# A change to a kernel

A Trainium2 kernel in Tile for eight cores. Each change is traced through the code before it is run; then its result is given, and at the end why.

## The inputs

From the reference program:

~~~python
kernel_name = 'mk_flamingo_gated_d1_seqx_r4_7c1413'
~~~

The reference program's inputs, by name, type and shape, before any split over the cores:

~~~text
x: bfloat16 [4, 512, 512]
ctx_2048: bfloat16 [4, 512, 512]
mask_Bx1xS2_ff0: bfloat16 [4, 1, 512]
g_xattn: bfloat16 [1]
g_ffn: bfloat16 [1]
L0_ffn_router: bfloat16 [512, 8]
L0_ffn_w_up_gate: bfloat16 [8, 512, 704]
L0_ffn_w_down: bfloat16 [8, 352, 512]
L0_ffn_shared_w_up_gate: bfloat16 [512, 2816]
L0_ffn_shared_w_down: bfloat16 [1408, 512]
~~~

## The kernel

This version passes the check below. Lines that stand in the diff are not repeated here, as marked.

~~~python
import numpy as np
import ml_dtypes
import concourse.bass as bass
from concourse import mybir
from concourse.replica_groups import get_cc_xor_peer_info
BF = mybir.dt.bfloat16
F32 = mybir.dt.float32
ACT = mybir.ActivationFunctionType
OP = mybir.AluOpType
AX = mybir.AxisListType
GROUPS = [list(range(8))]
P = 128
D = 512
NE = 8
HID = 352
JS = 1408
CAP = 640
CH = 96
EPS_LN = 1e-5
EPS_Q = 1e-12
FP8_MAX = 448.0
def input_shard_spec():
    return {
        "x": (("core_a", "core_b"), "hbm", None),
        "ctx_2048": (("core_a", "core_b"), None, None),
        "mask_Bx1xS2_ff0": (("core_a", "core_b"), None, None),
    }
def _consts(nc):
    c = np.zeros((P, 128 * 3 + CH), dtype=np.float32)
    c[:, 0:128] = np.eye(P)
    c[:, 128:256] = np.triu(np.ones((P, P)), 1)
    c[:, 256:384] = 1.0
    c[:, 384:384 + CH] = np.arange(1, CH + 1)[None, :]
    cb = nc.inline_tensor(c.astype(ml_dtypes.bfloat16), name="const_bf")
    cf = nc.inline_tensor(np.eye(P, dtype=np.float32), name="const_f32")
    sel = np.zeros((8, 8, 128), dtype=np.float32)
    for p in range(8):
        sel[p, :p, :] = 1.0
    cs = nc.inline_tensor(sel.reshape(64, 128).astype(ml_dtypes.bfloat16), name="const_sel")
    return cb, cf, cs
def kernel(tc, ins, outs):
    nc = tc.nc
    V, S, G, T, Y = nc.vector, nc.scalar, nc.gpsimd, nc.tensor, nc.sync
    x_d = ins["x"].rearrange("b (t p) d -> p (b t) d", p=P)
    ctx_d = ins["ctx_2048"].rearrange("b (k p) d -> p (b k) d", p=P)
    bias_d = ins["mask_Bx1xS2_ff0"].rearrange("b o d -> (b o) d")
    router_d = ins["L0_ffn_router"].rearrange("(k p) e -> p k e", p=P)
    wug_d, wd_d = ins["L0_ffn_w_up_gate"], ins["L0_ffn_w_down"]
    swug_d, swd_d = ins["L0_ffn_shared_w_up_gate"], ins["L0_ffn_shared_w_down"]
    out_d = outs[0].rearrange("b s d -> (b s) d")
    cb_d, cf_d, cs_d = _consts(nc)
    def sync_dep(a, b):
        tc.add_manual_dep(
# ... lines 54 to 204 stand in the diff
                    for gu in range(2):
                        o = pu[:, (gu * 2 + i) * 128:(gu * 2 + i) * 128 + 128]
                        c0 = gu * JS + (m0 + i) * 128
                        for k in range(4):
                            T.matmul(o, swug[:, k, c0:c0 + 128], xT[:, t, k, :], start=(k == 0), stop=(k == 3))
                sg = rot.tile([P, 256], BF, name=f"sg{t}{m0}", tag="sg")
                S.activation(sg[:, 0:n * 128], pu[:, 0:n * 128], ACT.Silu)
# ... lines 212 to 342 stand in the diff
                    cc.wait_entry_barrier(synchronizes=[every[:]])
                    for k in range(1, 8):
                        pr = get_cc_xor_peer_info(arm.logical ^ k, k, node_id_4=arm.node_id_4)
# ... lines 346 to 351 stand in the diff
~~~

## The check

Each version is built for the chip and then run in the instruction-level simulator with its race detector on. The run must end, and the outputs must be finite and agree with the reference within bounds. A version can fail by a data race, a semaphore race, a deadlock, NaN or inf, wrong values, a read of memory that it has not written, or a refusal by the build. The simulator fills memory that was never written with NaN and refuses most reads of bytes that still belong to an earlier tile. Tile gives a tile its slot at its first write; tiles of one tag take their slots in the order in which the code first writes them, while other ready work may be reordered; a deadlock over slots is found when the kernel is built.

## Change 1, to the kernel above

~~~diff
--- before.py
+++ after.py
@@ -54,151 +54,173 @@
             a.ins, b.ins.name,
             mybir.DependencyInfo(mybir.DependencyClass.Sync, mybir.DependencyReason.DATA),
             reason="keep the DMA queue clear for the exchange")
+    EP, EA, EV, EG = mybir.EngineType.PE, mybir.EngineType.Activation, mybir.EngineType.DVE, mybir.EngineType.Pool
     with tc.sbuf_pool(name="wts", bufs=1) as wp, tc.sbuf_pool(name="sb", bufs=1) as sb, \
-            tc.sbuf_pool(name="rot", bufs=3) as rot, \
+            tc.sbuf_pool(name="rot", bufs=4) as rot, \
             tc.psum_pool(name="acc", bufs=1) as pacc, tc.psum_pool(name="mm", bufs=6) as pmm:
         def mm(name):
             return pmm.tile([P, 512], F32, name=name, tag="mm")
-        x = sb.tile([P, 2, D], BF, name="x")
-        Y.dma_start(out=x[:], in_=x_d)
-        gx = sb.tile([P, 2], BF, name="gx")
-        S.dma_start(out=gx[:, 0:1], in_=ins["g_xattn"][:].partition_broadcast(P))
-        S.dma_start(out=gx[:, 1:2], in_=ins["g_ffn"][:].partition_broadcast(P))
-        ctx = sb.tile([P, 4, D], BF, name="ctx")
-        Y.dma_start(out=ctx[:], in_=ctx_d)
-        bias = sb.tile([P, D], BF, name="bias")
-        S.dma_start(out=bias[:], in_=bias_d.flatten().partition_broadcast(P))
-        idf = sb.tile([P, P], F32, name="idf")
-        Y.dma_start(out=idf[:], in_=cf_d[:])
-        cb = sb.tile([P, 384 + CH], BF, name="cb")
-        Y.dma_start(out=cb[:], in_=cb_d[:])
-        idb, tri, ones, iota1 = cb[:, 0:128], cb[:, 128:256], cb[:, 256:384], cb[:, 384:384 + CH]
-        router = sb.tile([P, 4, NE], BF, name="router")
-        S.dma_start(out=router[:], in_=router_d)
-        pid = nc.sync.partition_id()
-        sel = sb.tile([8, P], BF, name="sel")
-        Y.dma_start(out=sel[:], in_=cs_d[bass.ds(pid * 8, 8), :])
-        swug = wp.tile([P, 4, 2 * JS], BF, name="swug")
-        swd = wp.tile([P, 11, D], BF, name="swd")
-        wug = wp.tile([P, 4, NE * 704 + 32], BF, name="wug")
-        wd = wp.tile([P, NE, 3, D], BF, name="wd")
-        swug_v = swug_d.rearrange("(k p) m -> p k m", p=P)
-        G.memset(wug[:, :, NE * 704:], 0.0)
-        def load_su(c):
-            return [Y.dma_start(out=swug[:, :, c * 704:(c + 1) * 704], in_=swug_v[:, :, c * 704:(c + 1) * 704])]
-        def load_sd():
-            return [Y.dma_start(out=swd[:], in_=swd_d.rearrange("(k p) d -> p k d", p=P))]
-        def load_e(e):
-            return [
-                Y.dma_start(out=wug[:, :, e * 704:(e + 1) * 704], in_=wug_d[e].rearrange("(k p) m -> p k m", p=P)),
-                Y.dma_start(out=wd[:, e, 0:2, :], in_=wd_d[e, 0:256, :].rearrange("(k p) d -> p k d", p=P)),
-                Y.dma_start(out=wd[0:96, e, 2, :], in_=wd_d[e, 256:352, :]),
-            ]
-        load_su(0)
-        tg = sb.tile([P, 2], F32, name="tg")
-        S.activation(tg[:], gx[:], ACT.Tanh)
-        epsb = sb.tile([P, 1], F32, name="epsb")
-        V.memset(epsb[:], EPS_LN)
-        wrm = sb.tile([P, 1], F32, name="wrm")
-        S.activation(wrm[:], tg[:, 0:1], ACT.Square)
-        st = sb.tile([P, 2, 6], F32, name="st")
-        mv = sb.tile([P, 2, 2], F32, name="mv")
-        for t in range(2):
-            V.bn_stats(st[:, t, :], x[:, t, :])
-            V.bn_aggr(mv[:, t, :], st[:, t, :])
-        rstd = sb.tile([P, 2], F32, name="rstd")
-        S.activation(rstd[:], mv[:, :, 1], ACT.Sqrt, bias=epsb[:])
-        V.reciprocal(rstd[:], rstd[:])
-        xn = sb.tile([P, 2, D], F32, name="xn")
-        for t in range(2):
-            V.tensor_scalar(xn[:, t, :], x[:, t, :], mv[:, t, 0:1], rstd[:, t:t + 1], op0=OP.subtract, op1=OP.mult)
-        mx = sb.tile([P, 2], F32, name="mx")
-        V.tensor_reduce(out=mx[:, 0:1], in_=xn[:], axis=AX.XY, op=OP.max, apply_absolute_value=True)
-        V.tensor_reduce(out=mx[:, 1:2], in_=ctx[:], axis=AX.XY, op=OP.max, apply_absolute_value=True)
-        mxa = sb.tile([P, 8, 2], F32, name="mxa")
-        with tc.collective(replica_groups=GROUPS, shared_outs=[mxa[:]], sems=1) as cc:
-            (recv,) = cc.sems
-            inc = cc.remote_dma_broadcast_einops(mxa[:], mx[:], remote_sem=recv, repeat="R p f -> S p R f")
-            trig1 = cc.last_trigger
-            cc.wait_inc(recv, inc, acquire=[mxa[:]])
-        for c in range(1, 4):
-            for d in load_su(c):
+        def tl(name, shape, dt=F32):
+            return sb.tile(shape, dt, name=name)
+        mxx, mxc, cnt = tl("mxx", [P, 1]), tl("mxc", [P, 1]), tl("cnt", [1, NE], BF)
+        axx, axc, cnta = tl("axx", [P, 8, 1]), tl("axc", [P, 8, 1]), tl("cnta", [8, NE], BF)
+        yo = tl("yo", [P, 2, 2, 256], BF)
+        every = tl("every", [P, 7, 2, 2, 256], BF)
+        with tc.collective(replica_groups=GROUPS, shared_outs=[axx[:], axc[:], cnta[:], every[:]], sems=7) as cc, \
+                tc.manual_schedule(engines={EP, EA, EV, EG}):
+            sems = list(cc.sems)
+            gx = tl("gx", [P, 2], BF)
+            S.dma_start(out=gx[:, 0:1], in_=ins["g_xattn"][:].partition_broadcast(P))
+            S.dma_start(out=gx[:, 1:2], in_=ins["g_ffn"][:].partition_broadcast(P))
+            x = tl("x", [P, 2, D], BF)
+            for t in range(2):
+                Y.dma_start(out=x[:, t, :], in_=x_d[:, t, :])
+            ctx = tl("ctx", [P, 4, D], BF)
+            for h in range(2):
+                Y.dma_start(out=ctx[:, 2 * h:2 * h + 2, :], in_=ctx_d[:, 2 * h:2 * h + 2, :])
+            idf = tl("idf", [P, P])
+            Y.dma_start(out=idf[:], in_=cf_d[:])
+            bias = tl("bias", [P, D], BF)
+            Y.dma_start(out=bias[:], in_=bias_d.flatten().partition_broadcast(P))
+            cb = tl("cb", [P, 384 + CH], BF)
+            Y.dma_start(out=cb[:], in_=cb_d[:])
+            idb, tri, ones, iota1 = cb[:, 0:128], cb[:, 128:256], cb[:, 256:384], cb[:, 384:384 + CH]
+            router = tl("router", [P, 4, NE], BF)
+            Y.dma_start(out=router[:], in_=router_d)
+            swug = wp.tile([P, 4, 2 * JS], BF, name="swug")
+            swd = wp.tile([P, 11, D], BF, name="swd")
+            wug = wp.tile([P, 4, NE * 704 + 32], BF, name="wug")
+            wd = wp.tile([P, NE, 3, D], BF, name="wd")
+            swug_v = swug_d.rearrange("(k p) m -> p k m", p=P)
+            G.memset(wug[:, :, NE * 704:], 0.0)
+            def load_su(a, b):
+                return [Y.dma_start(out=swug[:, :, a:b], in_=swug_v[:, :, a:b])]
+            def load_e(e):
+                return [
+                    Y.dma_start(out=wug[:, :, e * 704:(e + 1) * 704], in_=wug_d[e].rearrange("(k p) m -> p k m", p=P)),
+                    Y.dma_start(out=wd[:, e, 0:2, :], in_=wd_d[e, 0:256, :].rearrange("(k p) d -> p k d", p=P)),
+                    Y.dma_start(out=wd[0:96, e, 2, :], in_=wd_d[e, 256:352, :]),
+                ]
+            load_su(0, 384)
+            tg = tl("tg", [P, 2])
+            S.activation(tg[:], gx[:], ACT.Tanh)
+            epsb = tl("epsb", [P, 1])
+            V.memset(epsb[:], EPS_LN)
+            onesf = tl("onesf", [P, 1])
+            V.memset(onesf[:], 1.0)
+            onesf2 = tl("onesf2", [1, P])
+            V.memset(onesf2[:], 1.0)
+            st, mv, rstd, xn = tl("st", [P, 2, 6]), tl("mv", [P, 2, 2]), tl("rstd", [P, 2]), tl("xn", [P, 2, D])
+            pmx = tl("pmx", [P, 2])
+            am = tl("am", [1, 2])
+            for t in range(2):
+                V.bn_stats(st[:, t, :], x[:, t, :])
+                V.bn_aggr(mv[:, t, :], st[:, t, :])
+                S.activation(rstd[:, t:t + 1], mv[:, t, 1:2], ACT.Sqrt, bias=epsb[:])
+            for t in range(2):
+                V.reciprocal(rstd[:, t:t + 1], rstd[:, t:t + 1])
+                V.tensor_scalar(xn[:, t, :], x[:, t, :], mv[:, t, 0:1], rstd[:, t:t + 1], op0=OP.subtract, op1=OP.mult)
+            V.tensor_reduce(out=pmx[:, 0:1], in_=xn[:], axis=AX.XY, op=OP.max, apply_absolute_value=True)
+            aC = tl("aC", [P, 4, D], BF)
+            for h in range(2):
+                S.activation(aC[:, 2 * h:2 * h + 2, :], ctx[:, 2 * h:2 * h + 2, :], ACT.Abs)
+            def spread(w, dst, out, sem):
+                p1 = mm(f"p1{w}")
+                T.transpose(p1[0:1, 0:128], pmx[:, w:w + 1], idf[:])
+                V.tensor_reduce(out=am[:, w:w + 1], in_=p1[0:1, 0:128], axis=AX.X, op=OP.max)
+                p2 = mm(f"p2{w}")
+                T.matmul(p2[:, 0:1], onesf2[:], am[0:1, w:w + 1], start=True, stop=True)
+                V.tensor_copy(dst[:], p2[:, 0:1])
+                inc = cc.remote_dma_broadcast_einops(out[:], dst[:], remote_sem=sem, repeat="R p f -> S p R f")
+                trig = cc.last_trigger
+                cc.wait_inc(sem, inc, acquire=[out[:]])
+                return trig
+            bg, xb = tl("bg", [P, D]), tl("xb", [P, 2, D])
+            G.tensor_tensor(bg[:], bias[:], tg[:, 0:1].to_broadcast([P, D]), op=OP.mult)
+            spread(0, mxx, axx, sems[0])
+            xnT = [mm("xnT0"), mm("xnT1")]
+            for j in range(4):
+                for t in range(2):
+                    T.transpose(xnT[j // 2][:, (j % 2) * 256 + t * 128:(j % 2) * 256 + t * 128 + 128],
+                                xn[:, t, j * 128:(j + 1) * 128], idf[:])
+            aX = tl("aX", [P, 2, D], BF)
+            for j in range(2):
+                S.activation(aX[:, j, :], xnT[j][:], ACT.Abs)
+            f1, f2 = tl("f1", [P, 2, D], BF), tl("f2", [P, D], BF)
+            V.tensor_tensor(f1[:], aC[:, 0:2, :], aC[:, 2:4, :], op=OP.max)
+            V.tensor_tensor(f2[:], f1[:, 0, :], f1[:, 1, :], op=OP.max)
+            V.tensor_tensor(f1[:, 0, 0:256], f2[:, 0:256], f2[:, 256:512], op=OP.max)
+            V.tensor_tensor(f2[:, 0:128], f1[:, 0, 0:128], f1[:, 0, 128:256], op=OP.max)
+            V.tensor_reduce(out=pmx[:, 1:2], in_=f2[:, 0:128], axis=AX.X, op=OP.max)
+            trig1 = spread(1, mxc, axc, sems[1])
+            loads = load_su(384, 704) + [d for a in range(704, 2816, 704) for d in load_su(a, a + 704)]
+            for e in range(NE):
+                loads += load_e(e)
+            loads.append(Y.dma_start(out=swd[:], in_=swd_d.rearrange("(k p) d -> p k d", p=P)))
+            for d in loads:
                 sync_dep(d, trig1)
-        for d in load_sd() + load_e(0):
-            sync_dep(d, trig1)
-        xnT = [mm("xnT0"), mm("xnT1")]
-        for j in range(4):
-            for t in range(2):
-                T.transpose(xnT[j // 2][:, (j % 2) * 256 + t * 128:(j % 2) * 256 + t * 128 + 128],
-                            xn[:, t, j * 128:(j + 1) * 128], idf[:])
-        bg = sb.tile([P, D], F32, name="bg")
-        V.tensor_scalar(bg[:], bias[:], tg[:, 0:1], None, op0=OP.mult)
-        xb = sb.tile([P, 2, D], F32, name="xb")
-        for t in range(2):
-            G.tensor_tensor(xb[:, t, :], x[:, t, :], bg[:], op=OP.add)
-        mxr = sb.tile([P, 2], F32, name="mxr")
-        V.tensor_reduce(out=mxr[:], in_=mxa[:].rearrange("p r w -> p w r"), axis=AX.X, op=OP.max)
-        pT = mm("pT")
-        T.transpose(pT[0:2, 0:128], mxr[:], idf[:])
-        am = sb.tile([2, 2], F32, name="am")
-        V.tensor_reduce(out=am[:, 0:1], in_=pT[0:2, 0:128], axis=AX.X, op=OP.max)
-        V.tensor_scalar(am[:, 0:1], am[:, 0:1], EPS_Q, 1.0 / FP8_MAX, op0=OP.max, op1=OP.mult)
-        V.reciprocal(am[:, 1:2], am[:, 0:1])
-        dg = sb.tile([2, 4], F32, name="dg")
-        V.tensor_scalar(dg[:, 0:2], idf[0:2, 0:2], am[:, 1:2], None, op0=OP.mult)
-        V.tensor_scalar(dg[:, 2:4], idf[0:2, 0:2], am[:, 0:1], None, op0=OP.mult)
-        onesf = sb.tile([2, P], F32, name="onesf")
-        V.memset(onesf[:], 1.0)
-        pS = mm("pS")
-        T.matmul(pS[:, 0:4], onesf[:], dg[:], start=True, stop=True)
-        sc = sb.tile([P, 4], F32, name="sc")
-        V.tensor_copy(sc[:], pS[:, 0:4])
-        sc20 = sb.tile([P, 2], F32, name="sc20")
-        V.tensor_scalar(sc20[:], sc[:, 0:2], float(2 ** 20), None, op0=OP.mult)
-        dq = sb.tile([P, 1], F32, name="dq")
-        V.scalar_tensor_tensor(dq[:], sc[:, 2:3], sc[:, 3:4], tg[:, 0:1], op0=OP.mult, op1=OP.mult)
-        def quant(dst, src, w, eng, name):
-            m = rot.tile([P, D], BF, name=name + "m", tag="qm")
-            S.activation(m[:], src, ACT.Abs, scale=sc20[:, w:w + 1])
-            V.tensor_scalar(m[:], m[:], 24576.0, None, op0=OP.max)
-            tt = rot.tile([P, D], F32, name=name + "t", tag="qt")
-            V.scalar_tensor_tensor(tt[:], src, sc[:, w:w + 1], m[:], op0=OP.mult, op1=OP.add)
-            eng.tensor_tensor(dst, tt[:], m[:], op=OP.subtract)
-        xq = sb.tile([P, 4, 256], BF, name="xq")
-        cq = sb.tile([P, 4, D], BF, name="cq")
-        for k in range(4):
-            quant(cq[:, k, :], ctx[:, k, :], 1, G if k < 3 else V, f"c{k}")
-        for j in range(2):
-            quant(xq[:, 2 * j:2 * j + 2, :].rearrange("p a b -> p (a b)"), xnT[j][:], 0, V, f"x{j}")
-        x1 = sb.tile([P, 2, D], F32, name="x1")
-        st2 = sb.tile([P, 2, 6], F32, name="st2")
-        mv2 = sb.tile([P, 2, 2], F32, name="mv2")
-        rstd2 = sb.tile([P, 2], F32, name="rstd2")
-        xn2 = sb.tile([P, 2, D], F32, name="xn2")
-        xhi = sb.tile([P, 2, D], BF, name="xhi")
-        xlo = sb.tile([P, 2, D], BF, name="xlo")
-        xT = sb.tile([P, 2, 4, 128], BF, name="xT")
-        xTl = sb.tile([P, 2, 4, 128], BF, name="xTl")
-        for t in range(2):
-            pa = mm(f"xa{t}")
+            pid = nc.sync.partition_id()
+            sel = tl("sel", [8, P], BF)
+            Y.dma_start(out=sel[:], in_=cs_d[bass.ds(pid * 8, 8), :])
+            for t in range(2):
+                G.tensor_tensor(xb[:, t, :], x[:, t, :], bg[:], op=OP.add)
+            sc, sc20, iv = tl("sc", [P, 2]), tl("sc20", [P, 2]), tl("iv", [P, 2])
+            def scales(w, src):
+                V.tensor_reduce(out=iv[:, w:w + 1], in_=src[:].rearrange("p r w -> p w r"), axis=AX.X, op=OP.max)
+                V.tensor_scalar(iv[:, w:w + 1], iv[:, w:w + 1], EPS_Q, 1.0 / FP8_MAX, op0=OP.max, op1=OP.mult)
+                V.reciprocal(sc[:, w:w + 1], iv[:, w:w + 1])
+                V.tensor_scalar(sc20[:, w:w + 1], sc[:, w:w + 1], float(2 ** 20), None, op0=OP.mult)
+            def quant(dst, src, ab, w, eng, name):
+                m = rot.tile([P, D], BF, name=name + "m", tag="qm")
+                V.tensor_scalar(m[:], ab, sc20[:, w:w + 1], 24576.0, op0=OP.mult, op1=OP.max)
+                tt = rot.tile([P, D], F32, name=name + "t", tag="qt")
+                V.scalar_tensor_tensor(tt[:], src, sc[:, w:w + 1], m[:], op0=OP.mult, op1=OP.add)
+                eng.tensor_tensor(dst, tt[:], m[:], op=OP.subtract)
+            xq, cq = tl("xq", [P, 4, 256], BF), tl("cq", [P, 4, D], BF)
+            scales(0, axx)
+            for j in range(2):
+                quant(xq[:, 2 * j:2 * j + 2, :].rearrange("p a b -> p (a b)"), xnT[j][:], aX[:, j, :], 0, G, f"x{j}")
+            scales(1, axc)
+            dq = tl("dq", [P, 1])
+            V.scalar_tensor_tensor(dq[:], iv[:, 0:1], iv[:, 1:2], tg[:, 0:1], op0=OP.mult, op1=OP.mult)
+            pa = [mm("xa0"), mm("xa1")]
             for k in range(4):
-                T.matmul(pa[:], xq[:, k, t * 128:(t + 1) * 128], cq[:, k, :], start=(k == 0), stop=(k == 3))
-            V.scalar_tensor_tensor(x1[:, t, :], pa[:], dq[:], xb[:, t, :], op0=OP.mult, op1=OP.add)
-            V.bn_stats(st2[:, t, :], x1[:, t, :])
-            V.bn_aggr(mv2[:, t, :], st2[:, t, :])
-            S.activation(rstd2[:, t:t + 1], mv2[:, t, 1:2], ACT.Sqrt, bias=epsb[:])
-            V.reciprocal(rstd2[:, t:t + 1], rstd2[:, t:t + 1])
-            V.tensor_scalar(xn2[:, t, :], x1[:, t, :], mv2[:, t, 0:1], rstd2[:, t:t + 1], op0=OP.subtract, op1=OP.mult)
-            S.activation(xhi[:, t, :], xn2[:, t, :], ACT.Copy)
-            G.tensor_tensor(xlo[:, t, :], xn2[:, t, :], xhi[:, t, :], op=OP.subtract)
-            for (src, dst, nm) in ((xhi, xT, "h"), (xlo, xTl, "l")):
+                quant(cq[:, k, :], ctx[:, k, :], aC[:, k, :], 1, G if k == 0 else V, f"c{k}")
+                for t in range(2):
+                    T.matmul(pa[t][:], xq[:, k, t * 128:(t + 1) * 128], cq[:, k, :], start=(k == 0), stop=(k == 3))
+            x1, xn2 = tl("x1", [P, 2, D]), tl("xn2", [P, 2, D])
+            st2, mv2, rstd2 = tl("st2", [P, 2, 6]), tl("mv2", [P, 2, 2]), tl("rstd2", [P, 2])
+            xhi, xlo = tl("xhi", [P, 2, D], BF), tl("xlo", [P, 2, D], BF)
+            xT, xTl = tl("xT", [P, 2, 4, 128], BF), tl("xTl", [P, 2, 4, 128], BF)
+            def ln2_a(t):
+                V.scalar_tensor_tensor(x1[:, t, :], pa[t][:], dq[:], xb[:, t, :], op0=OP.mult, op1=OP.add)
+                V.bn_stats(st2[:, t, :], x1[:, t, :])
+                V.bn_aggr(mv2[:, t, :], st2[:, t, :])
+                S.activation(rstd2[:, t:t + 1], mv2[:, t, 1:2], ACT.Sqrt, bias=epsb[:])
+            def ln2_b(t):
+                V.reciprocal(rstd2[:, t:t + 1], rstd2[:, t:t + 1])
+                V.tensor_scalar(xhi[:, t, :], x1[:, t, :], mv2[:, t, 0:1], rstd2[:, t:t + 1], op0=OP.subtract, op1=OP.mult)
+            def ln2_c(t):
+                V.tensor_scalar(xn2[:, t, :], x1[:, t, :], mv2[:, t, 0:1], rstd2[:, t:t + 1], op0=OP.subtract, op1=OP.mult)
+                G.tensor_tensor(xlo[:, t, :], xn2[:, t, :], xhi[:, t, :], op=OP.subtract)
+            def tr(src, dst, t, nm, on_act):
                 pt = pmm.tile([P, 4, 128], BF, name=f"pt{nm}{t}", tag="mm")
                 for j in range(4):
                     T.transpose(pt[:, j, :], src[:, t, j * 128:(j + 1) * 128], idb)
-                S.activation(dst[:, t, :, :], pt[:], ACT.Copy)
-        hs = sb.tile([P, 11, 256], BF, name="hs")
-        def shared_up(t):
-            for m0 in range(0, 11, 2):
+                if on_act:
+                    S.activation(dst[:, t, :, :], pt[:], ACT.Copy)
+                else:
+                    V.tensor_copy(dst[:, t, :, :], pt[:])
+            ln2_a(0)
+            V.reciprocal(rstd2[:, 0:1], rstd2[:, 0:1])
+            V.tensor_scalar(xhi[:, 0, :], x1[:, 0, :], mv2[:, 0, 0:1], rstd2[:, 0:1], op0=OP.subtract, op1=OP.mult)
+            ln2_a(1)
+            tr(xhi, xT, 0, "h", True)
+            ln2_b(1)
+            ln2_c(0)
+            ln2_c(1)
+            hs = tl("hs", [P, 11, 256], BF)
+            def su(t, m0):
                 n = min(2, 11 - m0)
                 pu = mm(f"su{t}{m0}")
                 for i in range(n):
@@ -212,131 +234,151 @@
                 V.tensor_tensor(hs[:, m0:m0 + n, t * 128:(t + 1) * 128],
                                 sg[:, 0:n * 128].rearrange("p (a b) -> p a b", b=128),
                                 pu[:, 256:256 + n * 128].rearrange("p (a b) -> p a b", b=128), op=OP.mult)
-        shared_up(0)
-        lg = sb.tile([P, 2, NE], F32, name="lg")
-        m8 = sb.tile([P, 2, 8], F32, name="m8")
-        i8 = sb.tile([P, 2, 8], mybir.dt.uint32, name="i8")
-        i8f = sb.tile([P, 2, 2], F32, name="i8f")
-        w2 = sb.tile([P, 2, 2], F32, name="w2")
-        M = sb.tile([P, 2, NE], BF, name="M")
-        M0 = sb.tile([P, 2, NE], F32, name="M0")
-        M1 = sb.tile([P, 2, NE], F32, name="M1")
-        Wc = sb.tile([P, 2, NE], F32, name="Wc")
-        io8 = sb.tile([P, NE], F32, name="io8")
-        V.tensor_scalar(io8[:], iota1[:, 0:NE], -1.0, None, op0=OP.add)
-        for t in range(2):
-            pl = mm(f"lg{t}")
-            for n, src in enumerate((xT, xTl)):
-                for k in range(4):
-                    T.matmul(pl[:, 0:NE], src[:, t, k, :], router[:, k, :], start=(n == 0 and k == 0), stop=(n == 1 and k == 3))
-            V.tensor_copy(lg[:, t, :], pl[:, 0:NE])
-            V.max(m8[:, t, :], lg[:, t, :])
-            V.max_index(i8[:, t, :], m8[:, t, :], lg[:, t, :])
-            V.tensor_copy(i8f[:, t, :], i8[:, t, 0:2])
-            V.tensor_tensor(w2[:, t, 1:2], m8[:, t, 0:1], m8[:, t, 1:2], op=OP.subtract)
-            S.activation(w2[:, t, 1:2], w2[:, t, 1:2], ACT.Tanh, scale=0.5)
-            V.tensor_scalar(w2[:, t, 0:1], w2[:, t, 1:2], 0.5, 0.5, op0=OP.mult, op1=OP.add)
-            V.tensor_scalar(w2[:, t, 1:2], w2[:, t, 1:2], -0.5, 0.5, op0=OP.mult, op1=OP.add)
-            V.tensor_scalar(M0[:, t, :], io8[:], i8f[:, t, 0:1], None, op0=OP.is_equal)
-            V.tensor_scalar(M1[:, t, :], io8[:], i8f[:, t, 1:2], None, op0=OP.is_equal)
-            V.tensor_tensor(M[:, t, :], M0[:, t, :], M1[:, t, :], op=OP.add)
-            V.tensor_scalar(M0[:, t, :], M0[:, t, :], w2[:, t, 0:1], None, op0=OP.mult)
-            V.scalar_tensor_tensor(Wc[:, t, :], M1[:, t, :], w2[:, t, 1:2], M0[:, t, :], op0=OP.mult, op1=OP.add)
-        pc = mm("pc")
-        for t in range(2):
-            T.matmul(pc[0:1, 0:NE], ones[:, 0:1], M[:, t, :], start=(t == 0), stop=(t == 1))
-        cnt = sb.tile([1, NE], BF, name="cnt")
-        V.tensor_copy(cnt[:], pc[0:1, 0:NE])
-        cnta = sb.tile([8, NE], BF, name="cnta")
-        with tc.collective(replica_groups=GROUPS, shared_outs=[cnta[:]], sems=1) as cc:
-            (recv,) = cc.sems
-            inc = cc.remote_dma_broadcast_einops(cnta[:], cnt[:], remote_sem=recv, repeat="R p f -> S (R p) f")
-            trig2 = cc.last_trigger
-            cc.wait_inc(recv, inc, acquire=[cnta[:]])
-        for e in range(1, NE):
-            for d in load_e(e):
-                sync_dep(d, trig1 if e < 2 else trig2)
-        lp = sb.tile([P, 2, NE], F32, name="lp")
-        lm = sb.tile([P, 2, NE], F32, name="lm")
-        Pm = sb.tile([P, 2, NE, CH], BF, name="Pm")
-        Pw = sb.tile([P, 2, NE, CH], BF, name="Pw")
-        for t in range(2):
-            pp = mm(f"pp{t}")
-            T.matmul(pp[:, 0:NE], tri, M[:, t, :], start=True, stop=(t == 0))
-            if t == 1:
-                T.matmul(pp[:, 0:NE], ones, M[:, 0, :], start=False, stop=True)
-            V.tensor_copy(lp[:, t, :], pp[:, 0:NE])
-            V.scalar_tensor_tensor(lm[:, t, :], lp[:, t, :], 1.0, M[:, t, :], op0=OP.add, op1=OP.mult)
+            lg, m8, i8f, w2 = tl("lg", [P, 2, NE]), tl("m8", [P, 2, 8]), tl("i8f", [P, 2, 2]), tl("w2", [P, 2, 2])
+            i8 = tl("i8", [P, 2, 8], mybir.dt.uint32)
+            M, M0, M1 = tl("M", [P, 2, NE], BF), tl("M0", [P, 2, NE]), tl("M1", [P, 2, NE])
+            Wc, io8 = tl("Wc", [P, 2, NE]), tl("io8", [P, NE])
+            def route_pe(t):
+                pl = mm(f"lg{t}")
+                for n, src in enumerate((xT, xTl)):
+                    for k in range(4):
+                        T.matmul(pl[:, 0:NE], src[:, t, k, :], router[:, k, :], start=(n == 0 and k == 0), stop=(n == 1 and k == 3))
+                V.tensor_copy(lg[:, t, :], pl[:, 0:NE])
+            def route_top(t):
+                V.max(m8[:, t, :], lg[:, t, :])
+                V.max_index(i8[:, t, :], m8[:, t, :], lg[:, t, :])
+                V.tensor_copy(i8f[:, t, :], i8[:, t, 0:2])
+                V.tensor_tensor(w2[:, t, 1:2], m8[:, t, 0:1], m8[:, t, 1:2], op=OP.subtract)
+                S.activation(w2[:, t, 1:2], w2[:, t, 1:2], ACT.Tanh, scale=0.5)
+                V.tensor_scalar(M0[:, t, :], io8[:], i8f[:, t, 0:1], None, op0=OP.is_equal)
+                V.tensor_scalar(M1[:, t, :], io8[:], i8f[:, t, 1:2], None, op0=OP.is_equal)
+                V.tensor_tensor(M[:, t, :], M0[:, t, :], M1[:, t, :], op=OP.add)
+            def route_w(t):
+                V.tensor_scalar(w2[:, t, 0:1], w2[:, t, 1:2], 0.5, 0.5, op0=OP.mult, op1=OP.add)
+                V.tensor_scalar(w2[:, t, 1:2], w2[:, t, 1:2], -0.5, 0.5, op0=OP.mult, op1=OP.add)
+                V.tensor_scalar(M0[:, t, :], M0[:, t, :], w2[:, t, 0:1], None, op0=OP.mult)
+                V.scalar_tensor_tensor(Wc[:, t, :], M1[:, t, :], w2[:, t, 1:2], M0[:, t, :], op0=OP.mult, op1=OP.add)
+            V.tensor_scalar(io8[:], iota1[:, 0:NE], -1.0, None, op0=OP.add)
+            su(0, 0)
+            tr(xhi, xT, 1, "h", True)
+            su(0, 2)
+            tr(xlo, xTl, 0, "l", False)
+            tr(xlo, xTl, 1, "l", False)
+            su(0, 4)
+            route_pe(0)
+            route_pe(1)
+            route_top(0)
+            route_top(1)
+            su(0, 6)
+            pc = mm("pc")
+            for t in range(2):
+                T.matmul(pc[0:1, 0:NE], ones[:, 0:1], M[:, t, :], start=(t == 0), stop=(t == 1))
+            V.tensor_copy(cnt[:], pc[0:1, 0:NE])
+            inc = cc.remote_dma_broadcast_einops(cnta[:], cnt[:], remote_sem=sems[2], repeat="R p f -> S (R p) f")
+            cc.wait_inc(sems[2], inc, acquire=[cnta[:]])
+            lp, lm = tl("lp", [P, 2, NE]), tl("lm", [P, 2, NE])
+            Pm, Pw = tl("Pm", [P, 2, NE, CH], BF), tl("Pw", [P, 2, NE, CH], BF)
+            for t in range(2):
+                pp = mm(f"pp{t}")
+                T.matmul(pp[:, 0:NE], tri, M[:, t, :], start=True, stop=(t == 0))
+                if t == 1:
+                    T.matmul(pp[:, 0:NE], ones, M[:, 0, :], start=False, stop=True)
+                V.tensor_copy(lp[:, t, :], pp[:, 0:NE])
+                V.scalar_tensor_tensor(lm[:, t, :], lp[:, t, :], 1.0, M[:, t, :], op0=OP.add, op1=OP.mult)
+            su(0, 8)
             for e in range(NE):
-                V.tensor_scalar(Pm[:, t, e, :], iota1, lm[:, t, e:e + 1], None, op0=OP.is_equal)
-        shared_up(1)
-        XeT = sb.tile([P, 4, NE * CH], BF, name="XeT")
-        for j in range(4):
-            for h in range(2):
-                pg = mm(f"pg{j}{h}")
-                for t in range(2):
-                    T.matmul(pg[:, 0:384], xhi[:, t, j * 128:(j + 1) * 128],
-                             Pm[:, t, h * 4:(h + 1) * 4, :].rearrange("p a b -> p (a b)"), start=(t == 0), stop=(t == 1))
-                if (j + h) % 2:
-                    V.tensor_copy(XeT[:, j, h * 384:(h + 1) * 384], pg[:, 0:384])
+                V.tensor_scalar(Pm[:, 0, e, :], iota1, lm[:, 0, e:e + 1], None, op0=OP.is_equal)
+            su(0, 10)
+            su(1, 0)
+            for e in range(NE):
+                V.tensor_scalar(Pm[:, 1, e, :], iota1, lm[:, 1, e:e + 1], None, op0=OP.is_equal)
+            su(1, 2)
+            route_w(0)
+            route_w(1)
+            su(1, 4)
+            su(1, 6)
+            su(1, 8)
+            su(1, 10)
+            XeT = tl("XeT", [P, 4, NE * CH], BF)
+            def gather(h):
+                for j in range(4):
+                    pg = mm(f"pg{j}{h}")
+                    for t in range(2):
+                        T.matmul(pg[:, 0:384], xhi[:, t, j * 128:(j + 1) * 128],
+                                 Pm[:, t, h * 4:(h + 1) * 4, :].rearrange("p a b -> p (a b)"), start=(t == 0), stop=(t == 1))
+                    if (j + h) % 2:
+                        V.tensor_copy(XeT[:, j, h * 384:(h + 1) * 384], pg[:, 0:384])
+                    else:
+                        S.activation(XeT[:, j, h * 384:(h + 1) * 384], pg[:, 0:384], ACT.Copy)
+            gather(0)
+            gather(1)
+            oe, Sc = tl("oe", [CH, NE, D], BF), tl("Sc", [CH, 2, NE, 128], BF)
+            def up(e):
+                pgt, put = mm(f"eg{e}"), mm(f"eu{e}")
+                for gu, pt in ((0, pgt), (1, put)):
+                    for m in range(3):
+                        c0 = e * 704 + gu * HID + m * 128
+                        for k in range(4):
+                            T.matmul(pt[:, m * CH:(m + 1) * CH], wug[:, k, c0:c0 + 128], XeT[:, k, e * CH:(e + 1) * CH],
+                                     start=(k == 0), stop=(k == 3))
+                sg = rot.tile([P, 3 * CH], BF, name=f"esg{e}", tag="esg")
+                S.activation(sg[:], pgt[:, 0:3 * CH], ACT.Silu)
+                he = rot.tile([P, 3, CH], BF, name=f"he{e}", tag="he")
+                V.tensor_tensor(he[:].rearrange("p a b -> p (a b)"), sg[:], put[:, 0:3 * CH], op=OP.mult)
+                return he
+            def down(e, he):
+                po = mm(f"po{e}")
+                for m in range(3):
+                    kp = P if m < 2 else 96
+                    T.matmul(po[0:CH, :], he[0:kp, m, :], wd[0:kp, e, m, :], start=(m == 0), stop=(m == 2))
+                if e % 2:
+                    V.tensor_copy(oe[:, e, :], po[0:CH, :])
                 else:
-                    S.activation(XeT[:, j, h * 384:(h + 1) * 384], pg[:, 0:384], ACT.Copy)
-        pb = mm("pb")
-        T.matmul(pb[:, 0:NE], sel[:], cnta[:], start=True, stop=True)
-        for t in range(2):
-            V.tensor_tensor(lp[:, t, :], lp[:, t, :], pb[:, 0:NE], op=OP.add)
-            V.scalar_tensor_tensor(Wc[:, t, :], lp[:, t, :], float(CAP), Wc[:, t, :], op0=OP.is_lt, op1=OP.mult)
-            for e in range(NE):
-                V.tensor_scalar(Pw[:, t, e, :], Pm[:, t, e, :], Wc[:, t, e:e + 1], None, op0=OP.mult)
-        Sc = sb.tile([CH, 2, NE, 128], BF, name="Sc")
-        for t in range(2):
-            pt = pmm.tile([P, NE, 128], BF, name=f"ps{t}", tag="mm")
-            for e in range(NE):
-                T.transpose(pt[0:CH, e, :], Pw[:, t, e, :], idb)
-            V.tensor_copy(Sc[:, t, :, :], pt[0:CH, :, :])
-        oe = sb.tile([CH, NE, D], BF, name="oe")
-        for e in range(NE):
-            pgt, put = mm(f"eg{e}"), mm(f"eu{e}")
-            for gu, pt in ((0, pgt), (1, put)):
-                for m in range(3):
-                    c0 = e * 704 + gu * HID + m * 128
-                    for k in range(4):
-                        T.matmul(pt[:, m * CH:(m + 1) * CH], wug[:, k, c0:c0 + 128], XeT[:, k, e * CH:(e + 1) * CH],
-                                 start=(k == 0), stop=(k == 3))
-            sg = rot.tile([P, 3 * CH], BF, name=f"esg{e}", tag="esg")
-            S.activation(sg[:], pgt[:, 0:3 * CH], ACT.Silu)
-            he = rot.tile([P, 3, CH], BF, name=f"he{e}", tag="he")
-            V.tensor_tensor(he[:].rearrange("p a b -> p (a b)"), sg[:], put[:, 0:3 * CH], op=OP.mult)
-            po = mm(f"po{e}")
-            for m in range(3):
-                kp = P if m < 2 else 96
-                T.matmul(po[0:CH, :], he[0:kp, m, :], wd[0:kp, e, m, :], start=(m == 0), stop=(m == 2))
-            if e % 2:
-                V.tensor_copy(oe[:, e, :], po[0:CH, :])
-            else:
-                S.activation(oe[:, e, :], po[0:CH, :], ACT.Copy)
-        yo = sb.tile([P, 2, 2, 256], BF, name="yo")
-        every = sb.tile([P, 7, 2, 2, 256], BF, name="every")
-        for t in range(2):
-            for h in range(2):
-                acc = pacc.tile([P, 256], F32, name=f"acc{t}{h}", tag=f"acc{h}")
-                for m in range(11):
-                    T.matmul(acc[:], hs[:, m, t * 128:(t + 1) * 128], swd[:, m, h * 256:(h + 1) * 256],
-                             start=(m == 0), stop=False)
+                    S.activation(oe[:, e, :], po[0:CH, :], ACT.Copy)
+            def combine_w(t):
+                V.tensor_tensor(lp[:, t, :], lp[:, t, :], pb[:, 0:NE], op=OP.add)
+                V.scalar_tensor_tensor(Wc[:, t, :], lp[:, t, :], float(CAP), Wc[:, t, :], op0=OP.is_lt, op1=OP.mult)
                 for e in range(NE):
-                    T.matmul(acc[:], Sc[:, t, e, :], oe[:, e, h * 256:(h + 1) * 256], start=False, stop=(e == NE - 1))
-                V.scalar_tensor_tensor(yo[:, t, h, :], acc[:], tg[:, 1:2], x1[:, t, h * 256:(h + 1) * 256],
-                                       op0=OP.mult, op1=OP.add)
-        own = out_d[0:256, :].rearrange("(t p) d -> p t d", t=2)
-        oth = out_d[256:2048, :].rearrange("(r t p) d -> p r t d", r=7, t=2)
-        with tc.collective(replica_groups=GROUPS, shared_outs=[every[:]], sems=4) as cc:
+                    V.tensor_scalar(Pw[:, t, e, :], Pm[:, t, e, :], Wc[:, t, e:e + 1], None, op0=OP.mult)
+            def combine_t(t):
+                pt = pmm.tile([P, NE, 128], BF, name=f"ps{t}", tag="mm")
+                for e in range(NE):
+                    T.transpose(pt[0:CH, e, :], Pw[:, t, e, :], idb)
+                V.tensor_copy(Sc[:, t, :, :], pt[0:CH, :, :])
+            hh = up(0)
+            for e in range(1, NE + 1):
+                hn = up(e) if e < NE else None
+                down(e - 1, hh)
+                hh = hn
+                if e == 3:
+                    pb = mm("pb")
+                    T.matmul(pb[:, 0:NE], sel[:], cnta[:], start=True, stop=True)
+                    combine_w(0)
+                elif e == 4:
+                    combine_w(1)
+                elif e == 5:
+                    combine_t(0)
+                elif e == 6:
+                    combine_t(1)
+            for t in range(2):
+                for h in range(2):
+                    acc = pacc.tile([P, 256], F32, name=f"acc{t}{h}", tag=f"acc{h}")
+                    for m in range(11):
+                        T.matmul(acc[:], hs[:, m, t * 128:(t + 1) * 128], swd[:, m, h * 256:(h + 1) * 256],
+                                 start=(m == 0), stop=False)
+                    for e in range(NE):
+                        T.matmul(acc[:], Sc[:, t, e, :], oe[:, e, h * 256:(h + 1) * 256], start=False, stop=(e == NE - 1))
+                    V.scalar_tensor_tensor(yo[:, t, h, :], acc[:], tg[:, 1:2], x1[:, t, h * 256:(h + 1) * 256],
+                                           op0=OP.mult, op1=OP.add)
+            own = out_d[0:256, :].rearrange("(t p) d -> p t d", t=2)
+            oth = out_d[256:2048, :].rearrange("(r t p) d -> p r t d", r=7, t=2)
             for arm in tc.SwitchCoreId([mybir.EngineType.Pool, mybir.EngineType.SP], n=256):
                 r = arm.logical % 8
                 if r:
                     pr = get_cc_xor_peer_info(arm.logical, r, node_id_4=arm.node_id_4)
                     for i in range(4):
                         t, h = i // 2, i % 2
-                        cc.remote_dma(every[:, r - 1, t, h, :], yo[:, t, h, :], remote_sem=cc.sems[i], pid=pr.peer_pid,
+                        cc.remote_dma(every[:, r - 1, t, h, :], yo[:, t, h, :], remote_sem=sems[3 + i], pid=pr.peer_pid,
                                       routing_id=pr.peer_routing_id, dma_engine_mask=pr.peer_dma_mask)
                 else:
                     tot = 0
@@ -346,6 +388,6 @@
                         tot += bin(pr.peer_dma_mask).count("1")
                     for i in range(4):
                         t, h = i // 2, i % 2
-                        cc.wait_inc(cc.sems[i], tot, acquire=[every[:, :, t, h, :]])
+                        cc.wait_inc(sems[3 + i], tot, acquire=[every[:, :, t, h, :]])
                         Y.dma_start(out=own[:, t, h * 256:(h + 1) * 256], in_=yo[:, t, h, :])
                         Y.dma_start(out=oth[:, :, t, h * 256:(h + 1) * 256], in_=every[:, :, t, h, :])
~~~

### Trace

1. Hunks in order.
 - Hunk 1, pools and setup: `rot` goes from `bufs=3` to `bufs=4`. One collective with `sems=7` replaces three. `tc.manual_schedule` covers PE, Activation, DVE and Pool.
 - Hunk 1, maxima: `spread` reduces across partitions before sending `mxx`/`mxc`. New tiles include `aC`, `aX`, `f1`, `f2`, `pmx`, `axx`, `axc`, `iv`. `quant` takes a ready absolute value. Loads are regrouped behind `trig1`.
 - Hunk 1, LN2: split into `ln2_a/b/c` and `tr`.
 - Hunk 2: routing, gather, experts and combine are re-ordered in `su`, `up`, `down`. The `mm` tag stays at 6 banks, and the `acc0`/`acc1` tags take 2.
 - Hunks 2 and 3: the final sends use `sems[3 + i]`.

2. Maximum of x. `pmx[:, 0:1]` is written by the reduce over `xn`. `T.transpose(p1[0:1, 0:128], pmx[:, w:w + 1], idf[:])` gives [1,128], and `am[:, w:w+1]` is [1,1]. The matmul with `onesf2` [1,128] yields [128,1]. Is column 1 of `pmx` read while still NaN? No: with w=0 only column 0 is an operand.

3. Maximum of ctx. `f1 = max(aC[0:2], aC[2:4])`, then 512, 256 and 128 columns through `f2`, `f1`, `f2`, and a final reduce over 128. Every column is covered, and taking a maximum of bf16 is exact. `pmx[:, 1:2]` is written before `spread(1, ...)`.

4. Scales. `axx` [128,8,1], rearranged to [128,1,8], reduces to `iv[:, w:w+1]`. `sc` is its reciprocal and `sc20` is that times 2^20. `dq` is `iv0*iv1*tg0`, as before. All of these are written before `quant` reads them.

5. Does the changed `m` break the FP8 rounding? `aC` is exact because ctx is bf16. `aX` rounds |xn| to bf16 before scaling, so `m` can be off by about two bf16 roundings. `m` only fixes the binade of the add. A value that crosses a binade lies within about 2^-8 of a power of two, and it rounds to that power on either grid. Values hold to within rounding.

6. Operands. `V.scalar_tensor_tensor(tt[:], src, ...)` has one PSUM input (`xnT[j]`) beside SBUF `m`. G's `tensor_tensor` calls touch SBUF only (inputs `bias`, `tg`, `x`, `bg`, `tt`, `m`, `xn2`, `xhi`). `pt` as [P,4,128] bf16 takes 1024 bytes, and `ps` as [P,8,128] takes 2048, one bank.

7. Do the six `mm` slots lock under fixed order?
 - First six writes: p10, p20, xnT0, xnT1, p11, p21. `xa0` and `xa1` are first written inside the k loop; p10 and p20 have been read long before.
 - Middle: `su(0,0)`, pth1, `su(0,2)`, ptl0, ptl1, `su(0,4)` each have their readers before the sixth successor.
 - Experts: eg0, eu0, eg1, eu1, po0, eg2; then eu2 takes eg0's slot, freed by `Silu` in `up(0)`.
 - `pb` is written at e=3 and last read by `combine_w(1)` at e=4. Between lie eg4, eu4 and po3, four live tiles with it.
 - Last: ps0 at e=5 and ps1 at e=6, copied at once.
 Every release precedes the claim in program order, so no cycle forms.

8. Cross-core waits. Each core triggers `sems[0]` before its `wait_inc`, likewise `sems[1]` and `sems[2]`. The three broadcasts and four final pieces use seven distinct semaphores, so no wait is met by another's increment. The retained `wait_entry_barrier` stands in the arm with `r == 0`, which sends nothing. How the builder orders the broadcasts' entry is not printed, and the Trainium skill does not say.

9. Loads. `load_su(0, 384)` is free. Then come 384–704, 704–1408, 1408–2112 and 2112–2816, which is 2*JS. All eight experts and `swd` follow `trig1`, whose inputs (`ctx`, `idf`) are loaded earlier. `sel` is read only by `pb`.

10. Routing order. `route_pe(0)` reads `xT` and `xTl` after the `tr` calls. `io8` is written before `route_top`. `route_w` runs after `Pm` is built from `lm` and before `combine_w`. `hs[:, :, 128:256]` comes from `su(1, ...)`, after `tr(xhi, xT, 1, ...)`. Nothing here reads ahead of its writer.

11. Space, per partition in bytes.
 - `wts`: swug 22528, swd 11264, wug 45312, wd 24576; total 103680.
 - `rot`: qm 1024, qt 2048, sg 512, esg 576, he 576 make 4736; times 4 is 18944 (formerly 14208).
 - `sb`: every 14336, oe 8192, XeT 6144, hs 5632.
 - `sb`, 4096 each: ctx, xn, aC, xb, cq, x1, xn2, Sc; 32768.
 - `sb`, Pm and Pw: 6144.
 - `sb`, 2048 each: yo, x, bg, aX, f1, xq, xhi, xlo, xT, xTl; 20480.
 - `sb`, rest: bias 1024, f2 1024, cb 960, idf 512, sel 256, router 64.
 These `sb` items come to 97536. The small tiles, padded to 32 bytes, add somewhat more than 1000.

12. The sum is 103680 + 18944 + 97536 = 220160 before the small tiles, or 215 KiB. The Trainium skill's SBUF page gives 224 KiB active and about 208 KiB (212992) usable after the descriptor scratch. Is anything shared? Every `sb` and `wts` tile has its own name and thus its own tag, with `bufs=1`, so tags do not share. The earlier version lacks aC, aX, f1, f2 (9216) and the fourth `rot` slot (4736), giving about 206200, which fits. The new total exceeds the limit by about 7 KiB.

13. Weighing. Dataflow, PSUM slots and semaphores close on the printed lines. The one count that does not close is space: the new absolute-value tiles and the fourth `rot` buffer take the total past the usable SBUF. That would be met at build, before any run, on every schedule. The doubt is whether the full 16 KiB scratch is reserved in this build; with the whole 224 KiB the tiles would fit. The forecast is a refusal for lack of space, held with moderate confidence.

Verdict before the run: the build refuses it (chance of passing: 42 in 100).

### Result

The version was refused by the build.

~~~text
ValueError: Not enough space for pool "rot" with 18.5 kb per partition, max_allocated=0 in MemoryType.SB. There was 9.46875 kb per partition left
Pool allocated at kernel.py:69
~~~

## Trying a fix

Steps 11 and 12 found it: rot's 18944 bytes are the message's 18.5 kb; its 9.46875 kb left leaves 9248 bytes missing. Three sb pairs with disjoint lives, ctx/hs, xn/xn2 and aC/Sc, save 4096 each and keep all four rot buffers.

~~~diff
--- before.py
+++ after.py
@@ -76,5 +76,5 @@
             for t in range(2):
                 Y.dma_start(out=x[:, t, :], in_=x_d[:, t, :])
-            ctx = tl("ctx", [P, 4, D], BF)
+            ctx = sb.tile([P, 4, D], BF, name="ctx", tag="ctx_hs")
             for h in range(2):
                 Y.dma_start(out=ctx[:, 2 * h:2 * h + 2, :], in_=ctx_d[:, 2 * h:2 * h + 2, :])
@@ -111,5 +111,6 @@
             onesf2 = tl("onesf2", [1, P])
             V.memset(onesf2[:], 1.0)
-            st, mv, rstd, xn = tl("st", [P, 2, 6]), tl("mv", [P, 2, 2]), tl("rstd", [P, 2]), tl("xn", [P, 2, D])
+            st, mv, rstd = tl("st", [P, 2, 6]), tl("mv", [P, 2, 2]), tl("rstd", [P, 2])
+            xn = sb.tile([P, 2, D], F32, name="xn", tag="xn_xn2")
             pmx = tl("pmx", [P, 2])
             am = tl("am", [1, 2])
@@ -122,5 +123,5 @@
                 V.tensor_scalar(xn[:, t, :], x[:, t, :], mv[:, t, 0:1], rstd[:, t:t + 1], op0=OP.subtract, op1=OP.mult)
             V.tensor_reduce(out=pmx[:, 0:1], in_=xn[:], axis=AX.XY, op=OP.max, apply_absolute_value=True)
-            aC = tl("aC", [P, 4, D], BF)
+            aC = sb.tile([P, 4, D], BF, name="aC", tag="aC_Sc")
             for h in range(2):
                 S.activation(aC[:, 2 * h:2 * h + 2, :], ctx[:, 2 * h:2 * h + 2, :], ACT.Abs)
@@ -189,5 +190,6 @@
                 for t in range(2):
                     T.matmul(pa[t][:], xq[:, k, t * 128:(t + 1) * 128], cq[:, k, :], start=(k == 0), stop=(k == 3))
-            x1, xn2 = tl("x1", [P, 2, D]), tl("xn2", [P, 2, D])
+            x1 = tl("x1", [P, 2, D])
+            xn2 = sb.tile([P, 2, D], F32, name="xn2", tag="xn_xn2")
             st2, mv2, rstd2 = tl("st2", [P, 2, 6]), tl("mv2", [P, 2, 2]), tl("rstd2", [P, 2])
             xhi, xlo = tl("xhi", [P, 2, D], BF), tl("xlo", [P, 2, D], BF)
@@ -220,5 +222,5 @@
             ln2_c(0)
             ln2_c(1)
-            hs = tl("hs", [P, 11, 256], BF)
+            hs = sb.tile([P, 11, 256], BF, name="hs", tag="ctx_hs")
             def su(t, m0):
                 n = min(2, 11 - m0)
@@ -313,5 +315,6 @@
             gather(0)
             gather(1)
-            oe, Sc = tl("oe", [CH, NE, D], BF), tl("Sc", [CH, 2, NE, 128], BF)
+            oe = tl("oe", [CH, NE, D], BF)
+            Sc = sb.tile([CH, 2, NE, 128], BF, name="Sc", tag="aC_Sc")
             def up(e):
                 pgt, put = mm(f"eg{e}"), mm(f"eu{e}")
~~~

Sharing frees 12288 bytes against 9248 missing, so 3040 remain. The last reads of ctx and aC are in quant for k == 3, and that of xn is in the transposes into xnT; each successor is first written later in program order, so no slot cycle should form. The main risk is a fault hidden until now, in the merged collective or the fixed schedule. Chance of passing: 77 in 100.

The patched version passed the check.

The run confirms that the three shared tags make `rot` fit and that the merged collective and fixed order pass; the patched version was not run on a chip. No run tested one pair alone, though any two save only 8192 bytes. The patch cures the fault. It gives up no overlap: `hs`, `xn2` and `Sc` already depended on the last readers of `ctx`, `xn` and `aC`. `cq` with `oe` was another pair open to sharing.

## Why change 1 failed

The rule that decides is that each tag in a pool keeps `bufs` slots of its largest tile, so a name of its own in `sb` keeps its bytes for the whole kernel, however early its last read. It comes from Tile's allocation rules; the limit comes from the message, close to the usable figure in the Trainium skill's SBUF page. Before the change, three `rot` slots and the absence of `aC`, `aX`, `f1` and `f2` kept the total below it.

On a chip. The build refuses this version, so no program exists and nothing reaches a chip.

The trace in hindsight. Steps 11 and 12 decided it, by the right cause: the large-tile sums of 103680, 18944 and 97536 recount exactly.

Step 11: the small tiles "add somewhat more than 1000" is too low; they come to 1920 bytes, `onesf2` alone taking 512. Step 12: "exceeds the limit by about 7 KiB" leaves them out; the build's shortfall is 9.03125 KiB.

The result settles step 13's doubt about the 16 KiB scratch: the space left implies about 212832 bytes usable, 160 under 208 KiB, a gap that is unexplained. Step 8 left open how the builder orders the broadcasts' entry; the patched version keeps those lines and passed. Step 5's claim about rounding could not be tested by a version that was not built; the patched version keeps those lines, and its values passed within the check's bounds.

To carry over. When a change adds tiles under tags of their own, enlarges the largest tile of a tag or raises `bufs` of a pool, add up every tag's slots per partition, padded small tiles included, against the usable 208 KiB or so of the SBUF page.
